# A change to a kernel

A Trainium2 kernel in raw Bass. Each change is traced through the code before it is run; then its result is given, and at the end why.

## The kernel

This version passes the check below. Parts that the changes do not touch are left out, as marked.

~~~python
import itertools
import math
import numpy as np
import concourse.bass as bass
from concourse import mybir
from contextlib import ExitStack
fp32 = mybir.dt.float32
bf16 = mybir.dt.bfloat16
ALU = mybir.AluOpType
ACT = mybir.ActivationFunctionType
AX = mybir.AxisListType
P = 128
N = 2048
CW = 512
NC = N // CW
TW = 128
NT = N // TW
TPC = CW // TW
EPS = 1e-5
CYCLES = 3
H2, H3 = 64, 32
BASE_COUPLING = 0.1
HEADS = 16
HD = P // HEADS
PAIRS = HEADS // 2
SCALE = float(HD) ** -0.5
MASK = -1.0e10 / SCALE
LORA_R = 16
LORA_SCALE = 32.0 / LORA_R
HALF = 64
MAXROW = 32
Q_ROWS = {0: (0, 8, 16), 1: (24, 40), 2: (48,)}
# ... lines 33 to 39 stand in the diff
GROUPS = EXPERTS // 2 + 1
def chunk(t, c):
    return t[:, c * CW:(c + 1) * CW]
def tile(t, i):
    return t[:, i * TW:(i + 1) * TW]
class SemBanks:
    SIZE = 64
    def __init__(self, nc, stack):
        self.banks = [[stack.enter_context(nc.semaphore(f"bank{b}_{i}")) for i in range(self.SIZE)] for b in range(2)]
        self.now = 0
    def next_phase(self):
        self.now = 1 - self.now
        return iter(self.banks[self.now])
    def clear_last(self, sp):
        last = self.banks[1 - self.now]
        assert last[-1].num - last[0].num == self.SIZE - 1
        sp.sem_clear(range(last[0].num, last[-1].num + 1))
class Names:
# ... lines 58 to 60 left out
    def sem(self, name):
        if self.sems:
            return next(self.sems)
        return self.stack.enter_context(self.nc.semaphore(f"{self.prefix}_{name}"))
    def sb(self, name, shape, dt):
        return self.stack.enter_context(self.nc.sbuf_tensor(f"{self.prefix}_{name}", shape, dt))
    def dram(self, name, shape, dt):
        return self.nc.dram_tensor(f"{self.prefix}_{name}", shape, dt, kind="Internal").ap()
def load_constants(nc, stack, ps, dram, k):
    n = Names(nc, stack, "k")
    for name in ("cn_w1", "cn_w2", "cn_w3", "cn_w4", "gc_w1", "gc_w2", "gc_w3", "router", "s_gate", "s_up", "s_down",
                 "wqkv0", "wproj0", "wqkv1", "wproj1", "wqT1", "wvT1"):
        k[name] = n.sb(name, list(dram[name].shape), fp32)
    for name in ("cn_b1", "cn_b2", "cn_b3", "cn_b4", "gc_b1", "gc_b2", "gc_b3", "arange", "bproj0", "gamma", "beta",
                 "bq1", "bk1", "bv1", "bproj1"):
        k[name] = n.sb(name, list(dram[name].shape), fp32)
    for name in ("aqT", "bq", "avT", "bv"):
        k[name] = n.sb(name, [P, 2, P], fp32)
    k["e_gate"] = n.sb("e_gate", [P, EXPERTS, ED], fp32)
    k["e_up"] = n.sb("e_up", [P, EXPERTS, ED], fp32)
    k["e_down"] = n.sb("e_down", [P, EXPERTS // 2, P], fp32)
    k["mean_of"] = n.sb("mean_of", [P, P], fp32)
    k["first_row"] = n.sb("first_row", [P, P], fp32)
    k["var_of"] = n.sb("var_of", [P, TPC, 32], fp32)
    k["own_tile"] = n.sb("own_tile", [P, TPC, TW], fp32)
# ... lines 86 to 101 stand in the diff
    k["eps"] = n.sb("eps", [P, 1], fp32)
    k["twist"] = n.sb("twist", [P, P], fp32)
    k_names = [name for name in k if name != "x" and name in dram and len(dram[name].shape) == 2]
    loads = [(k[name][:, :], dram[name]) for name in k_names]
    loads += [(k[name][:, :, :], dram[name]) for name in ("aqT", "bq", "avT", "bv")]
    loads += [(k["e_gate"][:, :, :], dram["e_gate"].rearrange("e h d -> h e d")),
              (k["e_up"][:, :, :], dram["e_up"].rearrange("e h d -> h e d")),
              (k["e_down"][:, :, :], dram["e_down"].rearrange("(g e) d h -> (e d) g h", e=2))]
# ... lines 110 to 118 stand in the diff
            sp.dma_start(k["x"][:, :], dram["x"]).then_inc(loaded, 16)
            for dst, src in early:
                sp.dma_start(dst, src).then_inc(loaded, 16)
            sp.wait_ge(loaded, 16 * (len(early) + 1))
        @block.vector
        def _(dve):
            nc.vector.memset(k["mean_of"][:, :], 1.0 / P)
            nc.vector.memset(k["ones"][:, :], 1.0)
            nc.vector.memset(k["eps"][:, :], EPS)
            nc.vector.memset(k["first_row"][:, :], 1.0)
            nc.vector.memset(k["var_of"][:, :, :], 0.0).then_inc(zeroed, 1)
            dve.wait_ge(zeroed, 1)
            for u in range(TPC):
                nc.vector.memset(k["var_of"][:, u, u:u + 1], 1.0 / P)
        @block.gpsimd
        def _(pool):
            pool.memset(k["own_tile"][:, :, :], 0.0).then_inc(tiled, 1)
            for c in range(NC):
                pool.wait_ge(tiled, c + 1)
                pool.affine_select(out=k["own_tile"][:, :, :], in_=k["own_tile"][:, :, :], compare_op=ALU.not_equal,
                                   fill=1.0, base=-32 * c, pattern=[[-1, TPC], [0, TW]],
                                   channel_multiplier=1).then_inc(tiled, 1)
            pool.memset(k["ident"][:, :], 0.0)
# ... lines 142 to 148 stand in the diff
            pool.wait_ge(made, 1)
            pool.affine_select(out=k["spread"][:, :, :, :], in_=k["spread"][:, :, :, :], compare_op=ALU.is_equal,
                               fill=0.0, base=0, pattern=[[-1, SUB], [-SUB, HEADS], [0, HD]], channel_multiplier=1)
            pool.affine_select(out=k["ident"][:, :], in_=k["ident"][:, :], compare_op=ALU.not_equal, fill=1.0,
                               base=0, pattern=[[-1, P]], channel_multiplier=1)
            pool.affine_select(out=k["identb"][:, :], in_=k["identb"][:, :], compare_op=ALU.not_equal, fill=1.0,
                               base=0, pattern=[[-1, P]], channel_multiplier=1)
            for b, (source, sign) in enumerate(((64, 1.0), (96, -1.0), (0, -1.0), (32, 1.0))):
# ... lines 157 to 165 stand in the diff
                               channel_multiplier=1).then_inc(made, 1)
            pool.wait_ge(made, 2)
            for part in (1, 2):
                pool.affine_select(out=k["pick"][:, :, :, :], in_=k["pick"][:, :, :, :], compare_op=ALU.not_equal,
                                   fill=1.0, base=-EXPERTS * part,
                                   pattern=[[-2, EXPERTS // 2], [-1, 2], [0, ED]],
                                   channel_multiplier=1).then_inc(made, 1)
                pool.wait_ge(made, 2 + part)
def layernorm(nc, prefix, ps, k, src, dst, gamma=None, beta=None, add_to=None, then=None):
    with ExitStack() as stack:
        n = Names(nc, stack, prefix, k["banks"])
        cen, sq, std, rstd = (k[name] for name in ("cen", "sq", "std", "rstd"))
        mean_ready, centred, squared = n.sem("mean_ready"), n.sem("centred"), n.sem("squared")
        var_ready, std_ready, rstd_ready = n.sem("var_ready"), n.sem("std_ready"), n.sem("rstd_ready")
        inverted = n.sem("inverted")
        spread, normed = n.sem("spread"), n.sem("normed")
        with nc.Block() as block:
            @block.sync
            def _(sp):
                k["banks"].clear_last(sp)
            @block.tensor
            def _(pe):
# ... lines 188 to 190 left out
                for c in range(NC):
                    pe.wait_ge(squared, c + 1)
                    for u in range(TPC):
                        mm = pe.matmul(ps[32 * c:32 * c + 32, NC, 0:TW], k["var_of"][:, u, :], tile(sq, TPC * c + u),
                                       start=(u == 0), stop=(u == TPC - 1))
                    mm.then_inc(var_ready, 1)
# ... lines 197 to 201 left out
            def _(dve):
# ... lines 203 to 209 left out
                nc.vector.tensor_tensor(rstd[:, :].rearrange("p (u t) -> p u t", u=TPC),
                                        std[:, None, :].to_broadcast([P, TPC, TW]), k["own_tile"][:, :, :], ALU.mult)\
                    .then_inc(rstd_ready, 1)
                for c in range(NC):
# ... lines 214 to 221 left out
                    nc.vector.scalar_tensor_tensor(out=chunk(add_to, c), in0=chunk(cen, c), scalar=beta,
                                                   in1=chunk(add_to, c), op0=ALU.add, op1=ALU.add)
            @block.scalar
            def _(act):
# ... lines 226 to 230 left out
                nc.scalar.activation(std[:, :], ps[:, NC, 0:TW], ACT.Sqrt, bias=k["eps"][:, 0:1]).then_inc(std_ready, 1)
                if then is not None:
                    nc.scalar.activation(k["warm"][:, :], k["eps"][:, :], then)
def coupled_ffn(nc, prefix, ps, k, xn, x):
    with ExitStack() as stack:
# ... lines 236 to 240 left out
        h1, h2, h3 = n.sb("h1", [P, N], fp32), n.sb("h2", [P, 2, CW], fp32), n.sb("h3", [P, CW], fp32)
        th, base, step = n.sb("th", [P, N], fp32), n.sb("base", [P, N], fp32), n.sb("step", [P, N], fp32)
        summed, halves, weights_in = n.sem("summed"), n.sem("halves"), n.sem("weights_in")
        g_mm, g_act, scal = n.sem("g_mm"), n.sem("g_act"), n.sem("scal")
        w1_done, h1_ready, w2_done, h2_ready = n.sem("w1_done"), n.sem("h1_ready"), n.sem("w2_done"), n.sem("h2_ready")
        w3_done, h3_ready, w4_done, th_ready = n.sem("w3_done"), n.sem("h3_ready"), n.sem("w4_done"), n.sem("th_ready")
        tw_done, base_ready, step_ready, updated = n.sem("tw_done"), n.sem("base_ready"), n.sem("step_ready"), n.sem("updated")
        cleared = n.sem("cleared")
        late_loads, k["late_loads"] = k["late_loads"], []
        G, T = 3, NC
        with nc.Block() as block:
            @block.sync
            def _(sp):
                k["banks"].clear_last(sp)
                for dst, src in late_loads:
                    sp.dma_start(dst, src).then_inc(weights_in, 16)
                if late_loads:
                    sp.wait_ge(weights_in, 16 * len(late_loads))
            if late_loads:
                @block.gpsimd
                def _(pool):
                    pool.memset(k["v_op"][:, :, :, :], 0.0).then_inc(cleared, 1)
                    pool.wait_ge(cleared, 1)
                    done = 1
                    for op in ("q_all", "k_all"):
                        for j in range(2):
                            pool.memset(k[op][HALF * j + MAXROW:HALF * j + HALF, :, :], 0.0).then_inc(cleared, 1)
                            done += 1
                            pool.wait_ge(cleared, done)
                    for j in range(2):
                        pool.memset(k["k_all"][HALF * j + MAXROW:HALF * j + MAXROW + 3, :, :], 1.0).then_inc(cleared, 1)
                        done += 1
                        pool.wait_ge(cleared, done)
                    pool.memset(k["v_op"][:, :, :, HD:HD + 1], 1.0)
            @block.tensor
            def _(pe):
# ... lines 277 to 316 left out
            def _(act):
# ... lines 318 to 349 left out
            def _(dve):
                nc.vector.tensor_reduce(total[:, :], xn[:, :], AX.X, ALU.add).then_inc(summed, 1)
                dve.wait_ge(g_act, 3)
                nc.vector.tensor_scalar(u[:, 0:1], gt[:, :], 0.5, 0.5, ALU.mult, ALU.add).then_inc(scal, 1)
                dve.wait_ge(scal, 1)
                nc.vector.tensor_scalar(u[:, 1:2], u[:, 0:1], 0.7, 0.15 - 0.5, ALU.mult, ALU.add).then_inc(scal, 1)
                nc.vector.tensor_scalar(u[:, 2:3], k["arange"][:, :], 2.0, None, ALU.mult).then_inc(scal, 1)
                dve.wait_ge(scal, 3)
                nc.vector.tensor_scalar(c0[:, :], u[:, 1:2], u[:, 2:3], BASE_COUPLING, ALU.mult, ALU.add)\
# ... lines 359 to 361 left out
                def constant_part(i, c):
                    dve.wait_ge(tw_done, i)
                    nc.vector.scalar_tensor_tensor(out=chunk(base, c), in0=ps[:, T + c, :], scalar=c0[:, 0:1],
                                                   in1=chunk(xn, c), op0=ALU.mult, op1=ALU.add)\
                        .then_inc(base_ready, 1)
                for s in range(CYCLES):
                    for c in range(NC - 1):
                        constant_part(NC * s + c + 1, c)
                    for c in range(NC):
# ... lines 371 to 379 left out
                        nc.vector.tensor_tensor(chunk(xn, c), chunk(base, c), chunk(step, c), ALU.add)\
                            .then_inc(updated, 1)
                        if s == CYCLES - 1:
                            dve.wait_ge(updated, i)
                            nc.vector.scalar_tensor_tensor(out=chunk(x, c), in0=chunk(xn, c), scalar=0.5,
                                                           in1=chunk(x, c), op0=ALU.mult, op1=ALU.add)
def moe_ffn(nc, prefix, ps, k, xn, x):
    with ExitStack() as stack:
        n = Names(nc, stack, prefix, k["banks"])
        E = EXPERTS
# ... lines 390 to 396 left out
        act_g = n.sb("act_g", [P, 2, CW], fp32)
        hid_a = n.sb("hid_a", [P, 2, CW], fp32)
        hid = n.sb("hid", [P, 2, CW], fp32)
        routed, chain, exped, parted = n.sem("routed"), n.sem("chain"), n.sem("exped"), n.sem("parted")
        turned, coef_ready, lg_ready = n.sem("turned"), n.sem("coef_ready"), n.sem("lg_ready")
        gate_done, up_done, silued, gated = n.sem("gate_done"), n.sem("up_done"), n.sem("silued"), n.sem("gated")
        bc_done, hid_ready, down_done, added = n.sem("bc_done"), n.sem("hid_ready"), n.sem("down_done"), n.sem("added")
        steps = [(c, g) for c in range(NC) for g in range(GROUPS)]
        def bcs(i):
            return i - i // GROUPS
        turn = ps[:, 6, :].bitcast(bf16)
        with nc.Block() as block:
            @block.sync
            def _(sp):
                k["banks"].clear_last(sp)
            @block.tensor
            def _(pe):
                for t in range(NT):
                    mm = pe.matmul(ps[:, 7, E * t:E * t + E], tile(xn, t), k["router"][:, :], start=True, stop=True)
                mm.then_inc(routed, 1)
                def gate_up(i):
                    c, g = steps[i]
# ... lines 419 to 426 left out
                def down(i):
                    c, g = steps[i]
# ... lines 429 to 434 left out
                    mm = pe.matmul(ps[:, 6 + c % 2, :], wd, hid[:, i % 2, :], start=(g == 0), stop=(g == GROUPS - 1))
                    mm.then_inc(down_done, 1)
                gate_up(0)
                gate_up(1)
                for c in range(NC):
# ... lines 440 to 443 left out
                    for t in range(TPC * c, TPC * c + TPC):
                        o = TW * (t % TPC)
                        mm = pe.transpose(turn[0:3 * E, o:o + TW], parts[:, t, :, :].rearrange("p a e -> p (a e)"),
                                          k["identb"][:, :])
                    mm.then_inc(turned, 1)
                pe.wait_ge(coef_ready, NC)
                def coefficients(i):
                    c, g = steps[i]
# ... lines 452 to 459 left out
                for i in range(len(steps)):
                    if i + 1 < len(steps):
# ... lines 462 to 464 left out
                    if i + 2 < len(steps):
                        gate_up(i + 2)
                down(len(steps) - 1)
            @block.scalar
            def _(act):
                act.wait_ge(lg_ready, 1)
                nc.scalar.activation(pr[:, :, :], lg[:, :, :], ACT.Exp).then_inc(exped, 1)
                for c in range(NC):
                    act.wait_ge(turned, c + 1)
                    nc.scalar.activation(chunk(coefT, c), turn[0:3 * E, 0:CW], ACT.Copy).then_inc(coef_ready, 1)
                for i in range(len(steps)):
# ... lines 476 to 480 left out
            def _(dve):
# ... lines 482 to 489 left out
                link(nc.vector.tensor_reduce(top[:, :, 0], scores, AX.X, ALU.max))
# ... lines 491 to 494 left out
                link(nc.vector.tensor_reduce(rsum[:, :, 0], pr[:, :, :], AX.X, ALU.add))
# ... lines 496 to 498 left out
                for r in range(2):
                    link(nc.vector.tensor_reduce(top[:, :, 0], left[:, :, :], AX.X, ALU.max))
                    link(nc.vector.tensor_tensor(sc[:, :, :], left[:, :, :], spread(top), ALU.is_equal))
                    link(nc.vector.tensor_tensor(sc[:, :, :], sc[:, :, :], rank[:, :, :], ALU.mult))
                    link(nc.vector.tensor_reduce(top[:, :, 0], sc[:, :, :], AX.X, ALU.max))
                    link(nc.vector.tensor_tensor(one[r][:, :, :], sc[:, :, :], spread(top), ALU.is_equal))
                    if r == 0:
                        link(nc.vector.scalar_tensor_tensor(out=pa[:, :, :], in0=one[0][:, :, :], scalar=-2.0,
                                                            in1=pr[:, :, :], op0=ALU.mult, op1=ALU.add))
                        left = pa
                link(nc.vector.tensor_tensor(sc[:, :, :], one[0][:, :, :], one[1][:, :, :], ALU.add))
# ... lines 510 to 517 left out
                for i, (c, g) in enumerate(steps):
# ... lines 519 to 532 left out
                    if g == 0 and c >= 1:
                        dve.wait_ge(down_done, i)
                        nc.vector.scalar_tensor_tensor(out=chunk(x, c - 1), in0=ps[:, 6 + (c - 1) % 2, :], scalar=0.5,
                                                       in1=chunk(x, c - 1), op0=ALU.mult, op1=ALU.add)\
                            .then_inc(added, 1)
                dve.wait_ge(down_done, len(steps))
                c = NC - 1
                nc.vector.scalar_tensor_tensor(out=chunk(x, c), in0=ps[:, 6 + c % 2, :], scalar=0.5,
                                               in1=chunk(x, c), op0=ALU.mult, op1=ALU.add)
class Plan:
    AHEAD = 6
    SETTLE = 5.0
    MARGIN = 1.6
    def __init__(self, causal):
        self.causal = causal
        self.windows = [(p, c) for c in range(NC) for p in range(PAIRS)]
        self.count = len(self.windows)
        self.step_no = {}
        for n in range(self.count):
# ... lines 552 to 557 stand in the diff
        self.fills_before = list(itertools.accumulate((o[0] == "fill" for o in self.uses), initial=0))
    def keys(self, n):
        return TPC * (self.windows[n][1] + 1) if self.causal else NT
    def fills(self, n):
        c = self.windows[n][1]
        if not self.causal:
            return [(q, j, CW) for q in range(TPC) for j in range(NC)]
        return [(q, j, CW if j < c else TW * (q + 1)) for q in range(TPC) for j in range(c + 1)]
    def first_query(self, n, kt):
        r = kt - TPC * self.windows[n][1]
        return (TW * r, True) if self.causal and r >= 0 else (0, False)
    def interleave(self):
        order, vector, scalar = [], 0.0, 0.0
        fills = [(n, f) for n in range(self.count) for f in range(len(self.fills(n)))]
        maxed, turned = {}, {}
        f = t = 0
        turn = 0
        while t < len(self.steps):
            n, i = self.steps[t]
            at_fill = vector if f < len(fills) and fills[f][0] < n + self.AHEAD else math.inf
            at_turn = math.inf
            if turn < self.count and turn in maxed and (turn < 2 or ("exp", turn - 1, 0) in turned):
                at_turn = max(maxed[turn] + self.SETTLE, scalar if turn > n else 0.0)
            at_step = math.inf
            if n in turned:
                at_step = max(scalar, turned[n] + self.MARGIN)
            first = min(at_fill, at_turn, at_step)
            if first == at_turn:
                order.append(("turn", turn, 0))
                turned[turn] = first
                turn += 1
            elif first == at_fill:
                m, g = fills[f]
                order.append(("fill", m, g))
                vector = first + 0.11 + 2 * self.fills(m)[g][2] / 960.0
                f += 1
                if g == len(self.fills(m)) - 1:
                    maxed[m] = vector
                    vector += 0.2
            else:
                order.append(("exp", n, i))
                turned["exp", n, i] = first
                q0, _ = self.first_query(n, i)
                scalar = first + (0.30 + 2 * (CW - q0) / 1400.0 + 1.0 / self.keys(n))
                t += 1
        assert f == len(fills) and turn == self.count
        return order
def attention(nc, prefix, ps, k, xn, x, wqkv, wproj, bproj, causal, lora):
    plan = Plan(causal)
    ST, SUM, MX = 3, 3, 4
    SLOTS = 6 * PAIRS * 2 // 4
    with ExitStack() as stack:
        n = Names(nc, stack, prefix, k["banks"])
        parts_dram = n.dram("parts", [2, 3, P, N], bf16)
        sums_dram = n.dram("sums", [HEADS, HD + 1, N], fp32)
        q_all, k_all, v_op, maxparts = (k[name] for name in ("q_all", "k_all", "v_op", "maxparts"))
        rest, num = k["sq"], k["cen"]
        bd = {name: n.sb("bd" + name, [P, P], fp32) for name in "qv"} if lora else {}
        wl = {name: n.sb("w" + name, [P, P], fp32) for name in "qv"} if lora else {}
        bias = (n.sb("biasq", [P, 1], fp32), k["bk1"]) if lora else None
        bias_v = n.sb("bias_v", [1, P], fp32) if lora else None
        part = n.sb("part", [P, 2, 3, N], bf16)
        q_max = [n.sb(f"q_max{a}", [P, CW], bf16) for a in range(2)]
        blockmax = n.sb("blockmax", [P, plan.AHEAD, TPC, 2, NC], fp32)
# ... lines 622 to 627 stand in the diff
        qk_done, hi_ready, rest_ready = n.sem("qk_done"), n.sem("hi_ready"), n.sem("rest_ready")
        mid_ready, lo_ready, v_done, v_ready = n.sem("mid_ready"), n.sem("lo_ready"), n.sem("v_done"), n.sem("v_ready")
        parts_sent = [n.sem(f"parts_sent{c}") for c in range(NC)]
# ... lines 631 to 636 stand in the diff
        den_in, num_in = [n.sem(f"den_in{c}") for c in range(NC)], [n.sem(f"num_in{c}") for c in range(NC)]
        inverted, spread = n.sem("inverted"), n.sem("spread")
        normed, projected = n.sem("normed"), n.sem("projected")
        lora_parts = (("q", "aqT", "bq", "wqT1"), ("v", "avT", "bv", "wvT1"))
        weights = [wl["q"][:, :] if lora else wqkv[:, 0:P], wqkv[:, P:2 * P]]
        weight_v = wl["v"][:, :] if lora else wqkv[:, 2 * P:3 * P]
        items = [(w, c) for c in range(NC) for w in (1, 0)]
        LOADED = 16 * 2 * 6
        def group(m):
            pair, c = plan.windows[m]
            return c if causal else pair
        def load_parts(queue, w, g):
            op, rows, sem = ((q_all, Q_ROWS, q_in), (k_all, K_ROWS, k_in))[w]
            for j in range(2):
                for p, firsts in rows.items():
                    for r in firsts:
                        lo = HALF * j + r
                        if causal:
                            cols = slice(CW * g, CW * g + CW)
                            source = parts_dram[w, p].rearrange("(a j d) n -> j d a n", j=2, d=HD)[j, :, :, cols]
                            queue.dma_start(op[lo:lo + HD, :, cols], source).then_inc(sem[g], 16)
                        else:
                            row = 2 * HD * g + HD * j
                            queue.dma_start(op[lo:lo + HD, g, :], parts_dram[w, p, row:row + HD, :]).then_inc(sem[g], 16)
        with nc.Block() as block:
            @block.tensor
            def _(pe):
                if lora:
                    for b, (name, a_t, b_m, _) in enumerate(lora_parts):
                        for u in range(2):
                            mm = pe.matmul(ps[:, b, 0:P], k[a_t][:, u, :], k[b_m][:, u, :], start=(u == 0), stop=(u == 1))
                        mm.then_inc(bd_mm, 1)
                    for b, (name, _, _, w_t) in enumerate(lora_parts):
# ... lines 670 to 678 left out
                for i, (w, c) in enumerate(items):
# ... lines 680 to 682 left out
                for t in range(NT):
                    out = ps[:, 4 + t // TPC, TW * (t % TPC):TW * (t % TPC) + TW]
                    mm = pe.matmul(out, tile(xn, t), weight_v, start=True, stop=not lora)
                    if lora:
                        mm = pe.matmul(out, k["ones"][:, :], bias_v[:, :], start=False, stop=True)
                    if t % TPC == TPC - 1:
                        mm.then_inc(v_done, 1)
                def free_slot(u):
                    if u < 2:
                        return
                    kind, m, _ = plan.uses[u - 2]
                    if kind == "turn":
                        pe.wait_ge(q_ready, m + 1)
                    else:
                        pe.wait_ge(mx_used, plan.fills_before[u - 2] + 1)
                def fill(m, f):
                    u = plan.use_no["fill", m, f]
                    qt, kc, width = plan.fills(m)[f]
                    pair, c = plan.windows[m]
                    if f == 0 and (m == 0 or group(m) != group(m - 1)) and m < len(q_in) * (PAIRS if causal else 1):
                        pe.wait_ge(q_in[group(m)], LOADED)
                        pe.wait_ge(k_in[group(m)], LOADED)
                    free_slot(u)
                    q0 = CW * c + TW * qt
                    for j in range(2):
# ... lines 708 to 719 stand in the diff
                    pair, c = plan.windows[m]
                    free_slot(u)
                    out = ps[:, MX + 2 * (u % 2), :]
                    pe.matmul(out, k["identb"][:, :], chunk(q_all[:, pair, :], c), start=True, stop=True)
                    pe.wait_ge(max_split, 4 * m + 4)
                    for qt in range(TPC):
                        mm = pe.matmul(tile(out, qt), maxparts[:, qt, :], k["identb"][:, :], start=False, stop=True,
                                       skip_group_check=True)
                    mm.then_inc(mx_filled, 1)
                def scores(m, i):
                    t = plan.step_no[m, i]
# ... lines 731 to 754 stand in the diff
                    if t == 0:
                        pe.wait_ge(v_ready, NC)
# ... lines 757 to 762 stand in the diff
                        if a >= b:
                            continue
                        o = -HALF_CW * half
                        for j in range(2):
                            g = 2 * half + j
                            mm = pe.matmul(ps[VC * g:VC * g + VW, SUM, a + o:b + o], v_op[:, i, 2 * pair + j, :],
                                           prob[:, (2 * t + j) % NP, a:b], start=(i == 0), stop=True,
                                           skip_group_check=True)
                    mm.then_inc(pv_done, 1)
                pe.wait_ge(rest_ready, len(items))
                pe.wait_ge(v_ready, NC)
                for kind, m, i in plan.order:
                    if kind == "fill":
                        fill(m, i)
                    elif kind == "turn":
# ... lines 778 to 789 stand in the diff
                pe.wait_ge(sums_ready, plan.count)
                for c in range(NC):
                    for t in range(SUB):
                        w = CW // SUB
                        mm = pe.matmul(ps[:, c, w * t:w * t + w], k["spread"][:, t, :, :].rearrange("p h d -> p (h d)"),
                                       den[:, c, :], start=True, stop=True)
                    mm.then_inc(spread, 1)
                for c in range(NC):
                    pe.wait_ge(normed, c + 1)
                    pe.matmul(ps[:, NC + c, :], wproj, chunk(num, c), start=True, stop=True).then_inc(projected, 1)
            @block.scalar
            def _(act):
                def high(i):
                    w, c = items[i]
                    act.wait_ge(qk_done, i + 1)
# ... lines 805 to 825 left out
                def keep_sums(m):
                    act.wait_ge(pv_done, plan.step_no[m, plan.keys(m) - 1] + 1)
                    if m >= 2:
                        act.wait_ge(sums_sent[m % 2], 16 * 4 * (m // 2))
                    nc.scalar.activation(sums[:, m % 2, :], ps[:, SUM, 0:HALF_CW], ACT.Copy).then_inc(sums_ready, 1)
                for kind, m, i in plan.order:
                    if kind == "turn":
                        u = plan.use_no["turn", m, 0]
                        act.wait_ge(mx_filled, u + 1)
                        if m >= 2:
                            act.wait_ge(st_filled, 2 * (plan.step_no[m - 2, plan.keys(m - 2) - 1] + 1))
                        nc.scalar.activation(q_max[m % 2][:, :], ps[:, MX + 2 * (u % 2), :], ACT.Copy).then_inc(q_ready, 1)
                    elif kind == "exp":
                        t = plan.step_no[m, i]
                        q0, _ = plan.first_query(m, i)
                        for j in range(2):
                            e = 2 * t + j
                            act.wait_ge(st_filled, e + 1)
                            if e >= NP and j == 0:
# ... lines 845 to 851 stand in the diff
            def _(dve):
                if lora:
                    for b, (name, _, _, _) in enumerate(lora_parts):
                        dve.wait_ge(bd_mm, b + 1)
                        nc.vector.scalar_tensor_tensor(out=bd[name][:, :], in0=ps[:, b, 0:P], scalar=LORA_SCALE,
                                                       in1=k["ident"][:, :], op0=ALU.mult, op1=ALU.add)\
                            .then_inc(bd_ready, 1)
                    for b, (name, _, _, _) in enumerate(lora_parts):
                        dve.wait_ge(w_mm, b + 1)
                        nc.vector.tensor_copy(wl[name][:, :], ps[:, 2 + b, 0:P]).then_inc(w_ready, 1)
                    nc.vector.tensor_copy(bias[0][:, :], ps[:, 4, 0:1]).then_inc(w_ready, 1)
                    nc.vector.tensor_copy(bias_v[:, :], ps[0:1, 5, 0:P]).then_inc(w_ready, 1)
                def remainder(i):
                    w, c = items[i]
# ... lines 866 to 869 left out
                    if lora:
                        nc.vector.scalar_tensor_tensor(out=chunk(rest, i % 4), in0=ps[:, i % 4, :], scalar=bias[w][:, 0:1],
                                                       in1=hi, op0=ALU.add, op1=ALU.subtract).then_inc(rest_ready, 1)
                    else:
                        nc.vector.tensor_tensor(chunk(rest, i % 4), ps[:, i % 4, :], hi, ALU.subtract).then_inc(rest_ready, 1)
                def low(i):
                    w, c = items[i]
                    dve.wait_ge(mid_ready, i + 1)
                    nc.vector.tensor_tensor(chunk(part[:, w, 2, :], c), chunk(rest, i % 4), chunk(part[:, w, 1, :], c),
                                            ALU.subtract).then_inc(lo_ready, 1)
                for i in range(len(items) + 1):
                    if i < len(items):
                        remainder(i)
                    if i >= 1:
                        low(i - 1)
                for kind, m, f in plan.order:
                    if kind != "fill":
                        continue
# ... lines 888 to 896 stand in the diff
                            dve.wait_ge(max_split, 4 * (m - plan.AHEAD + 1))
                        blocks = plan.windows[m][1] + 1 if causal else NC
                        nc.vector.tensor_reduce(negmax[:, m % plan.AHEAD, :, :], blockmax[:, m % plan.AHEAD, :, :, 0:blocks],
                                                AX.X, ALU.max, negate=True).then_inc(max_ready, 1)
                for c in range(NC):
                    dve.wait_ge(den_in[c], 16)
                    nc.vector.reciprocal(den[:, c, :], den[:, c, :]).then_inc(inverted, 1)
                for c in range(NC):
                    dve.wait_ge(num_in[c], 16)
                    dve.wait_ge(spread, c + 1)
                    nc.vector.tensor_tensor(chunk(num, c), chunk(num, c), ps[:, c, :], ALU.mult).then_inc(normed, 1)
                for c in range(NC):
                    dve.wait_ge(projected, c + 1)
                    into = xn if causal else x
                    nc.vector.scalar_tensor_tensor(out=chunk(into, c), in0=ps[:, NC + c, :], scalar=bproj,
                                                   in1=chunk(into, c), op0=ALU.add, op1=ALU.add)
            @block.gpsimd
# ... lines 914 to 920 stand in the diff
                        pool.wait_ge(mx_filled, plan.use_no["turn", m - 1, 0] + 1)
                    pool.tensor_copy(hi, least).then_inc(max_split, 1)
                    pool.wait_ge(max_split, 4 * m + 1)
                    pool.tensor_tensor(maxrest[:, :, :], least, hi, ALU.subtract).then_inc(max_split, 1)
                    pool.wait_ge(max_split, 4 * m + 2)
# ... lines 926 to 931 stand in the diff
                def send_parts(i):
                    w, c = items[i]
                    cols = slice(CW * c, CW * c + CW)
                    sp.wait_ge(lo_ready, i + 1)
                    sp.dma_start(parts_dram[w].rearrange("p r n -> r p n")[:, :, cols], part[:, w, :, cols])\
                        .then_inc(parts_sent[c], 16)
                def load_group(g):
                    for w in (1, 0):
                        load_parts(sp, w, g)
                def send_sums(m):
                    pair, c = plan.windows[m]
                    sp.wait_ge(sums_ready, m + 1)
                    for half in range(2):
                        for j in range(2):
                            row = VC * (2 * half + j)
                            q0 = CW * c + HALF_CW * half
                            sp.dma_start(sums_dram[2 * pair + j, :, q0:q0 + HALF_CW],
                                         sums[row:row + HD + 1, m % 2, :]).then_inc(sums_sent[m % 2], 16)
                def load_sums(c):
                    cols = slice(CW * c, CW * c + CW)
# ... lines 952 to 956 left out
                for i in range(len(items)):
                    send_parts(i)
                    if causal and i % 2 == 1 and i >= 3:
                        sp.wait_ge(parts_sent[i // 2 - 1], 16 * 2)
                        load_group(i // 2 - 1)
                if causal:
# ... lines 963 to 969 left out
                for m in range(plan.count):
                    send_sums(m)
                    if not causal and m + 3 < PAIRS:
# ... lines 973 to 975 left out
def macaron(nc, dram, out, stages="ABCDEF"):
    with ExitStack() as stack:
        n = Names(nc, stack, "m")
        ps = stack.enter_context(nc.psum_tensor("ps", [P, 8, CW], fp32))
# ... lines 980 to 983 left out
        k["std"], k["rstd"] = n.sb("std", [P, TW], fp32), n.sb("rstd", [P, CW], fp32)
# ... lines 985 to 1005 left out
        stored = n.sem("stored")
        with nc.Block() as block:
            @block.sync
            def _(sp):
                sp.dma_start(out, x[:, :]).then_inc(stored, 16)
                sp.wait_ge(stored, 16)
def layout(inputs):
# ... lines 1013 to 1029 left out
    for i, name in enumerate(("bq1", "bk1", "bv1")):
# ... lines 1031 to 1044 left out
def kernel(**inputs):
# ... lines 1046 to 1049 left out
    dram = {name: nc.dram_tensor(f"in_{name}", a.shape, mybir.dt.from_np(a.dtype), kind="ExternalInput").ap()
            for name, a in arrays.items()}
    out = nc.dram_tensor("out_x", (P, N), fp32, kind="ExternalOutput").ap()
# ... lines 1053 to 1055 left out
~~~

## The check

Each version is built for the chip and then run in the instruction-level simulator with its race detector on. The run must end, and the outputs must be finite and agree with the reference within bounds. A version can fail by a data race, a semaphore race, a deadlock, NaN or inf, wrong values, a read of memory that it has not written, or a refusal by the build. The simulator fills memory that was never written with NaN and refuses most reads of bytes that still belong to an earlier tile.

## Change 1, to the kernel above

~~~diff
--- before.py
+++ after.py
@@ -33,7 +33,8 @@
 K_ROWS = {0: (0, 24, 48), 1: (8, 40), 2: (16,)}
 SUB = P // HEADS
 VC, VW = 32, 16
-NP = 8
+NP = 12
+LOWEST = -3.0e38
 HALF_CW = CW // 2
 EXPERTS = 8
 ED = 64
@@ -86,16 +87,12 @@
     k["ident"] = n.sb("ident", [P, P], fp32)
     k["identb"] = n.sb("identb", [P, P], bf16)
     k["ones"] = n.sb("ones", [1, P], fp32)
-    k["mask_q"] = n.sb("mask_q", [P, TW], bf16)
-    k["mask_k"] = n.sb("mask_k", [P, TW], bf16)
+    k["mask_q"] = n.sb("mask_q", [P, CW], bf16)
     k["pick"] = n.sb("pick", [3 * EXPERTS, EXPERTS // 2, 2, ED], bf16)
     k["spread"] = n.sb("spread", [P, SUB, HEADS, HD], fp32)
     k["q_all"] = n.sb("q_all", [P, PAIRS, N], bf16)
     k["k_all"] = n.sb("k_all", [P, PAIRS, N], bf16)
     k["v_op"] = n.sb("v_op", [P, NT, HEADS, VW], fp32)
-    k["ident_h"] = n.sb("ident_h", [P, 2, TW], bf16)
-    k["hide_q"] = n.sb("hide_q", [P, 2, TW], bf16)
-    k["hide_k"] = n.sb("hide_k", [P, 2, TW], bf16)
     k["maxparts"] = n.sb("maxparts", [P, TPC, P], bf16)
     loaded, made, zeroed = n.sem("loaded"), n.sem("made"), n.sem("zeroed")
     tiled = n.sem("tiled")
@@ -110,9 +107,6 @@
     is_early = [name[:3] in ("cn_", "gc_", "ara") for name in k_names] + [False] * (len(loads) - len(k_names))
     early = [load for load, e in zip(loads, is_early) if e]
     k["late_loads"] = [load for load, e in zip(loads, is_early) if not e]
-    k["late_loads"] += [(k[half][HALF * j:HALF * j + HALF, h, :], k[whole][HALF * h:HALF * h + HALF, :])
-                        for half, whole in (("ident_h", "identb"), ("hide_q", "mask_q"), ("hide_k", "mask_k"))
-                        for j in range(2) for h in range(2)]
     with nc.Block() as block:
         @block.sync
         def _(sp):
@@ -142,7 +136,6 @@
             pool.memset(k["identb"][:, :], 0.0)
             pool.memset(k["twist"][:, :], 0.0)
             pool.memset(k["mask_q"][:, :], 0.0)
-            pool.memset(k["mask_k"][:, :], MASK)
             pool.memset(k["maxparts"][:, :, :], 0.0)
             pool.memset(k["spread"][:, :, :, :], 1.0)
             pool.memset(k["pick"][:, :, :, :], 1.0).then_inc(made, 1)
@@ -157,9 +150,7 @@
                 block_b = k["twist"][:, 32 * b:32 * b + 32]
                 pool.affine_select(out=block_b, in_=block_b, compare_op=ALU.not_equal, fill=sign,
                                    base=-source, pattern=[[-1, 32]], channel_multiplier=1)
-            pool.affine_select(out=k["mask_q"][:, :], in_=k["mask_q"][:, :], compare_op=ALU.is_ge, fill=MASK,
-                               base=0, pattern=[[-1, TW]], channel_multiplier=1)
-            pool.affine_select(out=k["mask_k"][:, :], in_=k["mask_k"][:, :], compare_op=ALU.is_gt, fill=0.0,
+            pool.affine_select(out=k["mask_q"][:, CW - TW:], in_=k["mask_q"][:, CW - TW:], compare_op=ALU.is_ge, fill=MASK,
                                base=0, pattern=[[-1, TW]], channel_multiplier=1)
             pool.affine_select(out=k["pick"][:, :, :, :], in_=k["pick"][:, :, :, :], compare_op=ALU.is_equal,
                                fill=0.0, base=0, pattern=[[-2, EXPERTS // 2], [-1, 2], [0, ED]],
@@ -552,6 +543,10 @@
             for i in range(self.keys(n)):
                 self.step_no[n, i] = len(self.step_no)
         self.steps = list(self.step_no)
+        delay = 3 if causal else 2
+        self.due = {}
+        for t, (n, i) in enumerate(self.steps):
+            self.due.setdefault(t + delay + (i == 0), []).append(t)
         self.order = self.interleave()
         self.uses = [o for o in self.order if o[0] != "exp"]
         self.use_no = {o: u for u, o in enumerate(self.uses)}
@@ -622,6 +617,8 @@
         negmax = n.sb("negmax", [P, plan.AHEAD, TPC, 2], fp32)
         maxrest = n.sb("maxrest", [P, TPC, 2], fp32)
         prob = n.sb("prob", [P, NP, CW], fp32)
+        hidden = n.sb("hidden", [P, 3, 2, CW], bf16) if causal else None
+        diagonal = {t: d for d, t in enumerate(t for t, (m, i) in enumerate(plan.steps) if plan.first_query(m, i)[1])}
         sums = n.sb("pv", [P, 2, HALF_CW], fp32)
         den = n.sb("den", [P, NC, CW // SUB], fp32)
         bd_mm, bd_ready, w_mm, w_ready = n.sem("bd_mm"), n.sem("bd_ready"), n.sem("w_mm"), n.sem("w_ready")
@@ -631,6 +628,7 @@
         groups = PAIRS if not causal else NC
         q_in, k_in = ([n.sem(f"{w}_in{g}") for g in range(groups)] for w in "qk")
         mx_filled, mx_used, max_ready = n.sem("mx_filled"), n.sem("mx_used"), n.sem("max_ready")
+        prob_masked = n.sem("prob_masked")
         max_split, q_ready, st_filled = n.sem("max_split"), n.sem("q_ready"), n.sem("st_filled")
         prob_ready, pv_done, sums_ready = n.sem("prob_ready"), n.sem("pv_done"), n.sem("sums_ready")
         sums_sent = [n.sem(f"sums_sent{a}") for a in range(2)]
@@ -708,12 +706,6 @@
                         head = slice(HALF * j, HALF * j + HALF)
                         mm = pe.matmul(ps[:, MX + 2 * (u % 2) + j, 0:width], q_all[head, pair, q0:q0 + TW],
                                        k_all[head, pair, CW * kc:CW * kc + width], start=True, stop=True)
-                    if causal and kc == c:
-                        for h in range(2):
-                            for j in range(2):
-                                head = slice(HALF * j, HALF * j + HALF)
-                                mm = pe.matmul(ps[:, MX + 2 * (u % 2) + j, width - TW:width], k["ident_h"][head, h, :],
-                                               k["hide_q"][head, h, :], start=False, stop=True, skip_group_check=True)
                     mm.then_inc(mx_filled, 1)
                 def turn_max(m):
                     u = plan.use_no["turn", m, 0]
@@ -731,24 +723,14 @@
                     pair, _ = plan.windows[m]
                     if i == 0:
                         pe.wait_ge(q_ready, m + 1)
-                    q0, masked = plan.first_query(m, i)
+                    q0, _ = plan.first_query(m, i)
                     for j in range(2):
                         e = 2 * t + j
                         head = slice(HALF * j, HALF * j + HALF)
                         if e >= ST:
                             pe.wait_ge(prob_ready, e - ST + 1)
-                        mm = pe.matmul(ps[:, e % ST, q0:CW], k_all[head, pair, TW * i:TW * i + TW],
-                                       q_max[m % 2][head, q0:CW], start=True, stop=True)
-                        if not masked:
-                            mm.then_inc(st_filled, 1)
-                    if masked:
-                        for h in range(2):
-                            for j in range(2):
-                                head = slice(HALF * j, HALF * j + HALF)
-                                mm = pe.matmul(ps[:, (2 * t + j) % ST, q0:q0 + TW], k["ident_h"][head, h, :],
-                                               k["hide_k"][head, h, :], start=False, stop=True, skip_group_check=True)
-                                if h == 1:
-                                    mm.then_inc(st_filled, 1)
+                        pe.matmul(ps[:, e % ST, q0:CW], k_all[head, pair, TW * i:TW * i + TW], q_max[m % 2][head, q0:CW],
+                                  start=True, stop=True).then_inc(st_filled, 1)
                 def sum_values(t):
                     m, i = plan.steps[t]
                     pair, _ = plan.windows[m]
@@ -757,6 +739,8 @@
                     if i == 0 and m > 0:
                         pe.wait_ge(sums_ready, m)
                     pe.wait_ge(prob_ready, 2 * t + 2)
+                    if t in diagonal:
+                        pe.wait_ge(prob_masked, diagonal[t] + 1)
                     q0, _ = plan.first_query(m, i)
                     for half in range(2):
                         a, b = max(q0, HALF_CW * half), HALF_CW * half + HALF_CW
@@ -778,12 +762,11 @@
                         turn_max(m)
                     else:
                         scores(m, i)
-                        t = plan.step_no[m, i]
-                        if i % 2 == 1 and t >= 3:
-                            sum_values(t - 3)
-                            sum_values(t - 2)
-                for t in (len(plan.steps) - 2, len(plan.steps) - 1):
-                    sum_values(t)
+                        for t in plan.due.get(plan.step_no[m, i], []):
+                            sum_values(t)
+                for late in sorted(t for t in plan.due if t >= len(plan.steps)):
+                    for t in plan.due[late]:
+                        sum_values(t)
                 pe.wait_ge(inverted, NC)
                 pe.wait_ge(mx_used, plan.fills_before[-1])
                 pe.wait_ge(prob_ready, 2 * len(plan.steps))
@@ -845,7 +828,7 @@
                                 act.wait_ge(pv_done, t - NP // 2 + 1)
                             nc.scalar.activation(prob[:, e % NP, q0:CW], ps[:, e % ST, q0:CW], ACT.Exp, scale=SCALE)\
                                 .then_inc(prob_ready, 1)
-                        if i == 1 and m > 0:
+                        if m > 0 and plan.step_no[m - 1, plan.keys(m - 1) - 1] in plan.due.get(t, []):
                             keep_sums(m - 1)
                 keep_sums(plan.count - 1)
             @block.vector
@@ -888,9 +871,16 @@
                     u = plan.use_no["fill", m, f]
                     qt, kc, width = plan.fills(m)[f]
                     dve.wait_ge(mx_filled, u + 1)
-                    nc.vector.tensor_reduce(blockmax[:, m % plan.AHEAD, qt, :, kc],
-                                            ps[:, MX + 2 * (u % 2):MX + 2 * (u % 2) + 2, 0:width], AX.X, ALU.max)\
-                        .then_inc(mx_used, 1)
+                    if causal and kc == plan.windows[m][1]:
+                        for j in range(2):
+                            reduce = nc.vector.tensor_tensor_reduce(
+                                hidden[:, u % 3, j, 0:width], ps[:, MX + 2 * (u % 2) + j, 0:width], k["mask_q"][:, CW - width:CW],
+                                1.0, LOWEST, ALU.add, ALU.max, blockmax[:, m % plan.AHEAD, qt, j, kc:kc + 1])
+                        reduce.then_inc(mx_used, 1)
+                    else:
+                        nc.vector.tensor_reduce(blockmax[:, m % plan.AHEAD, qt, :, kc],
+                                                ps[:, MX + 2 * (u % 2):MX + 2 * (u % 2) + 2, 0:width], AX.X, ALU.max)\
+                            .then_inc(mx_used, 1)
                     if f == len(plan.fills(m)) - 1:
                         dve.wait_ge(mx_used, plan.fills_before[u] + 1)
                         if m >= plan.AHEAD:
@@ -914,7 +904,7 @@
             def _(pool):
                 rows = maxparts[:, :, :].rearrange("p q (j r) -> p q j r", j=2)
                 hi, mid, lo = (rows[:, :, :, MAXROW + p] for p in range(3))
-                for m in range(plan.count):
+                def split(m):
                     least = negmax[:, m % plan.AHEAD, :, :]
                     pool.wait_ge(max_ready, m + 1)
                     if m > 0:
@@ -926,6 +916,24 @@
                     pool.tensor_copy(mid, maxrest[:, :, :]).then_inc(max_split, 1)
                     pool.wait_ge(max_split, 4 * m + 3)
                     pool.tensor_tensor(lo, maxrest[:, :, :], mid, ALU.subtract).then_inc(max_split, 1)
+                filled, turned = -1, -1
+                done = 0
+                for kind, m, i in plan.order:
+                    if kind == "fill" and i == len(plan.fills(m)) - 1:
+                        filled = m
+                    elif kind == "turn":
+                        turned = m
+                    elif kind == "exp" and plan.step_no[m, i] in diagonal:
+                        t = plan.step_no[m, i]
+                        q0, _ = plan.first_query(m, i)
+                        e = 2 * t % NP
+                        own = prob[:, e:e + 2, q0:q0 + TW]
+                        pool.wait_ge(prob_ready, 2 * t + 2)
+                        pool.affine_select(out=own, in_=own, compare_op=ALU.is_ge, fill=0.0, base=0,
+                                           pattern=[[0, 2], [1, TW]], channel_multiplier=-1).then_inc(prob_masked, 1)
+                    if done <= filled and done <= turned + 1:
+                        split(done)
+                        done += 1
             @block.sync
             def _(sp):
                 k["banks"].clear_last(sp)
~~~

### Trace

1. The diff in order.
- `NP` 8 to 12, `LOWEST` added: slots of `prob`.
- `mask_q` widened to [P, CW]; `mask_k`, `ident_h`, `hide_q`, `hide_k` dropped, with their loads, memset and select. `mask_q` is selected only in its last TW columns.
- `Plan.due`: when each `sum_values(t)` is issued.
- New `hidden` [P,3,2,CW] bf16, `diagonal`, semaphore `prob_masked`.
- PE: the mask matmuls leave `fill` (banks 4-7) and `scores` (banks 0-2); `sum_values` waits on `prob_masked` and follows `due`.
- ACT: `keep_sums(m-1)` moves to the step where its last product is due.
- DVE: own-chunk fills use `tensor_tensor_reduce` into `blockmax`.
- Pool: `split` is interleaved with `affine_select` on `prob`.

2. Removed names. `late_loads` loses 12 DMAs, and its wait is `16 * len(late_loads)`, so the count follows. No printed line still reads `mask_k`, `ident_h`, `hide_q` or `hide_k`. `mask_q` is zeroed before `pick`'s memset raises `made`; `pool.wait_ge(made, 1)` precedes the select, and attention runs in a later block.

3. Mask direction for the maximum. Partition is query p, column is key x. The select keeps p - x >= 0 and otherwise fills MASK. The read is `k["mask_q"][:, CW - width:CW]`: qt=0, width=128 reads columns 384..511, all triangle; qt=2, width=384 reads 128..511, so 256 zeros and then the triangle; qt=3 reads all 512. The triangle meets the last 128 keys each time, where the old matmul put it. Every query keeps its own key, so no maximum is MASK.

4. Is the DVE instruction legal? in0 is fp32 PSUM, in1 is bf16 SBUF: one PSUM tensor input, which the Trainium skill's PSUM page permits. The output is SBUF bf16, and the accumulator target `blockmax[..., kc:kc + 1]` is [P,1] fp32. The operation is a maximum, and `hidden` is never read. Even a rounded maximum would only shift numerator and denominator of the softmax together. The Trainium skill does not say how the builder treats a bf16 side output, so a small risk stays.

5. Could `hidden[:, u % 3]` be rewritten while an older write is in flight? For u, DVE waits `mx_filled >= u+1`. Before filling use u-1, PE ran `free_slot(u-1)`, which for a fill at u-3 waits `mx_used >= fills_before[u-3]+1`. That wait precedes the increment DVE sees. Slot u%3 was last used at u-3 or earlier, so its write is complete. A turn at u-3 writes no `hidden`, and older fills are covered by earlier waits. Closed.

6. `mx_used` is raised once per fill, on the j=1 instruction. Does it cover j=0? The Trainium skill describes VectorE as strict FIFO, and the j=1 instruction runs behind j=0 on that queue. `blockmax` is then read after `dve.wait_ge(mx_used, plan.fills_before[u] + 1)`, so a same-engine read after write has a semaphore. The two instructions write different elements and read different banks. PE refills those banks only after `free_slot`. A whole-bank matmul of use u+1 goes to the other bank pair.

7. `due`, causal, delay 3. Window 0 has 4 keys: t=0 is due at 4, t=1 at 4, t=2 at 5, t=3 at 6; window 1: t=4 at 8, t=5 at 8. Products stay in order, and step 7 has none. The last of 320 steps: t=317, 318, 319 are due at 320, 321, 322, taken by the `late` loop. Non-causal, delay 2: 0 and 1 at 3, 2 at 4; the last two of 512 go to the tail. Each t is issued once, so `pv_done` still counts steps.

8. Handover of bank SUM. Let L be window m-1's last step. PE issues `sum_values(L)` after scores L+3; ACT calls `keep_sums(m-1)` after exp L+3, waiting `pv_done >= L+1`. Step L+1 is due at L+5 and waits `sums_ready >= m`. Could scores L+4 or L+5 block on ACT standing in `keep_sums`? `keep_sums` needs the product already issued at L+3 and, from the third window on, the sends of the window two back (`sums_sent`); afterwards exp L+4 runs. For L=3: product 3 at step 6, keep after exp 6, product 4 at step 8. Step L+3 lies in window m because each window has at least 4 keys. Non-causal gives L+2 and L+4. No cycle.

9. `prob` slots. Step t uses (2t)%12 and the next. exp t waits `pv_done >= t-5`, so product t-6 has completed. It was due at t-3 or t-2, before scores t. At t=6, slots 0 and 1 need product 0, issued at step 4. The mask slice starts at e = 0, 2, ..., 10, so `e:e + 2` ends at 12 at most. `2 * t % NP` parses as (2t)%12.

10. Pool select. The partition is key p, the column is query x, and x - p >= 0 is kept. r=0 acts on columns 0:128, r=3 on 384:512. Columns below q0 are neither written nor read, since `a = max(q0, ...)`. Pool waits `prob_ready >= 2t+2`, covering both heads; PE waits `prob_masked >= diagonal[t]+1`; the next exp in the slot waits for that product. Thus write, select, read and rewrite are ordered. `diagonal` numbers steps in rising t, as Pool meets them: 4 per window, 128 in all. Each core selects in its own partitions.

11. Could the unmasked exp spoil anything? Future keys may exceed the maximum, giving values above 1; the select replaces them rather than multiplying. An overflow needs a scaled score more than about 88 above the maximum. The input layout is left out, but queries and keys of 8 dimensions, projected from the layernormed `xn`, make this unlikely.

12. Does the Pool loop lose a `split`, given one `if` per event? `split(m)` needs `filled >= m` and `turned >= m-1`. Turn m appears only after both, and m+1 cannot qualify before turn m, so at most one is ever pending. First trips: last fill of 0 gives split 0; turn 0 or the last fill of 1, whichever is later, gives split 1; split 31 comes before turn 31. Each split waits only for earlier fills and turn m-1. A mask at t waits for exp t, which needs scores t and product t-6, both at or before that position. PE's turn m needs splits already placed. DVE's `max_split` wait concerns m-6, whose turn precedes because fills require m < n+6. All edges point backwards in `plan.order`; no deadlock.

13. Semaphores in attention: 7 + 4 + 4 + 16 + 3 + 1 + 3 + 3 + 2 + 8 + 4 = 55 for the non-causal call, below 64.

14. Space. Growth is 8192 (`prob`) + 6144 (`hidden`) + 768 - 256 - 1536 = 13312 bytes. The large printed residents: `q_all` and `k_all` 65536, `v_op` 16384, `part` 24576, `prob` 24576, four [P,N] fp32 buffers 32768, `spread` 4096, expert weights 6144, LoRA operands 4096. With the smaller ones, the attention phase comes near 211000 bytes if causal is without LoRA, against about 208 KiB, and near 213600, more than that, if both flags hold. Several weight shapes, and the flags of each call, are left out, so the total cannot be formed exactly. `hidden` is allocated only `if causal`, and LoRA buffers only `if lora`; with the flags on different calls, room remains. This is the least settled point.

15. Weighing. No fault on order, counts or values was found. The riskiest new access is Pool's in-place select on `prob`, closed by `pe.wait_ge(prob_masked, diagonal[t] + 1)` and the `pv_done` wait before reuse. What remains is a build refusal over space or over the reduce instruction, neither shown by the printed lines. The forecast is a pass.

Verdict before the run: it passes the check (chance of passing: 77 in 100).

### Result

The version passed the check. It also gave the right result on a Trainium2 chip.

## Why change 1 passed

A near version failed with a data race:

~~~text
RaceCondition: Single-core race (core 0)
WRITE(ba_hidden) without proper synchronization with prior op WRITE(ba_hidden) which is DVE instruction #92, but this WRITE is only synchronized with DVE instructions through #89.
[cut]
~~~

From that version to this one:

~~~diff
--- before.py
+++ after.py
@@ -618,5 +618,5 @@
         maxrest = n.sb("maxrest", [P, TPC, 2], fp32)
         prob = n.sb("prob", [P, NP, CW], fp32)
-        hidden = n.sb("hidden", [P, 2, CW], bf16)
+        hidden = n.sb("hidden", [P, 3, 2, CW], bf16) if causal else None
         diagonal = {t: d for d, t in enumerate(t for t, (m, i) in enumerate(plan.steps) if plan.first_query(m, i)[1])}
         sums = n.sb("pv", [P, 2, HALF_CW], fp32)
@@ -875,5 +875,5 @@
                         for j in range(2):
                             reduce = nc.vector.tensor_tensor_reduce(
-                                hidden[:, j, 0:width], ps[:, MX + 2 * (u % 2) + j, 0:width], k["mask_q"][:, CW - width:CW],
+                                hidden[:, u % 3, j, 0:width], ps[:, MX + 2 * (u % 2) + j, 0:width], k["mask_q"][:, CW - width:CW],
                                 1.0, LOWEST, ALU.add, ALU.max, blockmax[:, m % plan.AHEAD, qt, j, kc:kc + 1])
                         reduce.then_inc(mx_used, 1)
~~~

The place most easily broken is the scratch output `hidden`, which nothing reads but which own-chunk fills keep rewriting. At use `u`, DVE passes `dve.wait_ge(mx_filled, u + 1)`. Before that fill's matmuls, PE ran `free_slot(u)`. When use `u - 2` is a fill, that call waits `pe.wait_ge(mx_used, plan.fills_before[u - 2] + 1)`. DVE therefore knows that fill `u - 2` has finished, but inside a window nothing tells it that `u - 1` has; only after a window's last fill does it wait with `dve.wait_ge(mx_used, plan.fills_before[u] + 1)`. `free_slot(u - 1)` does the same for `u - 3`. With `hidden[:, u % 3, j, 0:width]`, the last possible writer of the slot is `u - 3`, which that chain covers even if `u - 2` is a turn.

The near version wrote `hidden[:, j, 0:width]`, so consecutive own-chunk fills hit the same bytes. In chunk 0 all four fills of a window are of that kind. Its message reports a WRITE of `ba_hidden` against DVE instruction #92, ordered only through #89, which fits this lag. Which uses those two ids belong to is not printed.

The rule comes from the message and the waits in the code: a same-engine rewrite on DVE still needs a semaphore path or an explicit drain. The other new accesses are ordered too: Pool's select sits between `prob_ready` and `prob_masked`, and slot reuse waits on `pv_done`. The near version on a chip: not run.

The trace in hindsight. The forecast was right. Step 5 decided the near version's point: it proved that slot `u % 3` is complete through `free_slot(u - 1)`, although step 15 ranked Pool's select on `prob` as riskier. The counts recompute: 13312 bytes of growth, 55 semaphores, 320 and 512 steps, 128 masked steps. Step 14's totals near 211000 and 213600 rest on left-out weight shapes and call flags. Step 11 rests on a left-out layout and a likelihood. Step 4 left open how the builder treats the bf16 side output. The result settles that the build accepts both the space and the reduce instruction, and that the values hold for the tested inputs, in the simulator and on the chip.

To carry over. When a DVE reduce gains a scratch output that nothing reads, count how many uses back the semaphore chain proves complete, and give the scratch enough slots that the last writer of each one is at least that far back.
